# A change to a kernel

A Trainium2 kernel in raw Bass. Each change is traced through the code before it is run; then its result is given, and at the end why.

## The inputs

From the reference program:

~~~python
kernel_name = 'mk_hybrid_d4_jaxref_r8_7088c0'
~~~

The reference program's inputs, by name, type and shape:

~~~text
L0_attn_a_x: float32 [4, 512, 128]
L0_attn_a_c_attn_w: float32 [384, 128]
L0_attn_a_c_attn_b: float32 [384]
L0_attn_a_q2l_w: float32 [32, 8]
L0_attn_a_q2l_b: float32 [32]
L0_attn_a_kv2l_w: float32 [32, 8]
L0_attn_a_kv2l_b: float32 [32]
L0_attn_a_l2o_w: float32 [8, 32]
L0_attn_a_l2o_b: float32 [8]
L0_attn_a_wqk_w: float32 [32, 32]
L0_attn_a_wqk_b: float32 [32]
L0_attn_a_cproj_w: float32 [128, 128]
L0_attn_a_cproj_b: float32 [128]
L0_attn_b_w_qkv: float32 [384, 128]
L0_attn_b_w_fc: float32 [128, 128]
L0_attn_b_b_fc: float32 [128]
L0_attn_b_gamma: float32 [128]
L0_attn_b_beta: float32 [128]
L0_ffn_Wg: float32 [128, 8]
L0_ffn_W1: float32 [8, 128, 176]
L0_ffn_W2: float32 [8, 128, 176]
L0_ffn_W3: float32 [8, 176, 128]
L0_ffn_Ws1: float32 [128, 352]
L0_ffn_Ws2: float32 [128, 352]
L0_ffn_Ws3: float32 [352, 128]
L1_attn_a_norm_w: float32 [128]
L1_attn_a_a: float32 [16, 64, 64]
L1_attn_a_b: float32 [16, 8, 64]
L1_attn_a_c: float32 [16, 64, 8]
L1_attn_a_skip: float32 [16, 8]
L1_attn_a_w_out: float32 [128, 128]
L1_attn_a_b_out: float32 [128]
L1_attn_b_Wqkv: float32 [384, 128]
L1_attn_b_bqkv: float32 [384]
L1_attn_b_Wproj: float32 [128, 128]
L1_attn_b_bproj: float32 [128]
L1_attn_b_scale: float32 []
L1_ffn_router_weight: float32 [16, 128]
L1_ffn_e_bias: float32 [16]
L1_ffn_gate_w: float32 [16, 64, 128]
L1_ffn_up_w: float32 [16, 64, 128]
L1_ffn_down_w: float32 [16, 128, 64]
L1_ffn_sh_gate_w: float32 [128, 128]
L1_ffn_sh_up_w: float32 [128, 128]
L1_ffn_sh_down_w: float32 [128, 128]
L2_attn_a_in_proj_w: float32 [512, 128]
L2_attn_a_conv_w: float32 [256, 4]
L2_attn_a_conv_b: float32 [256]
L2_attn_a_x_proj_w: float32 [96, 256]
L2_attn_a_dt_proj_w: float32 [256, 64]
L2_attn_a_dt_proj_b: float32 [256]
L2_attn_a_A_log: float32 [256, 16]
L2_attn_a_D: float32 [256]
L2_attn_a_out_proj_w: float32 [128, 256]
L2_attn_b_in_proj_w: float32 [512, 128]
L2_attn_b_conv_w: float32 [256, 4]
L2_attn_b_conv_b: float32 [256]
L2_attn_b_x1_proj_w: float32 [40, 256]
L2_attn_b_dt1_proj_w: float32 [256, 8]
L2_attn_b_dt1_proj_b: float32 [256]
L2_attn_b_A1_log: float32 [256, 16]
L2_attn_b_D1: float32 [256]
L2_attn_b_x2_proj_w: float32 [40, 256]
L2_attn_b_dt2_proj_w: float32 [256, 8]
L2_attn_b_dt2_proj_b: float32 [256]
L2_attn_b_A2_log: float32 [256, 16]
L2_attn_b_D2: float32 [256]
L2_attn_b_out_proj_w: float32 [128, 256]
L2_ffn_w1_w: float32 [512, 128]
L2_ffn_w1_s: float32 [512]
L2_ffn_w2_w: float32 [512, 128]
L2_ffn_w2_s: float32 [512]
L2_ffn_h1_w: float32 [512, 512]
L2_ffn_h1_s: float32 [512]
L2_ffn_h2_w: float32 [512, 512]
L2_ffn_h2_s: float32 [512]
L2_ffn_w3_w: float32 [128, 512]
L2_ffn_w3_s: float32 [128]
L3_attn_a_Wq: float32 [256, 128]
L3_attn_a_Wk: float32 [256, 128]
L3_attn_a_Wv: float32 [256, 128]
L3_attn_a_Wo: float32 [128, 256]
L3_attn_b_Wk: float32 [128, 128]
L3_attn_b_Wv: float32 [128, 128]
L3_attn_b_Wr: float32 [128, 128]
L3_attn_b_Wo: float32 [128, 128]
L3_attn_b_time_decay: float32 [128]
L3_attn_b_time_first: float32 [128]
L3_ffn_phi_w: float32 [2048, 128]
L3_ffn_phi_b: float32 [2048]
L3_ffn_expert_w: float32 [64, 128, 128]
L3_ffn_expert_b: float32 [64, 128]
~~~

## The kernel

This version passes the check below. Parts that the changes do not touch are left out, as marked.

~~~python
from contextlib import ExitStack, contextmanager
import numpy as np
import concourse.bass as bass
from concourse import mybir
F32 = mybir.dt.float32
BF16 = mybir.dt.bfloat16
F16 = mybir.dt.float16
U32 = mybir.dt.uint32
ALU = mybir.AluOpType
ACT = mybir.ActivationFunctionType
AX = mybir.AxisListType
P = 128
BATCH, TIME = 4, 512
TOKENS = BATCH * TIME
CHUNK = 512
CHUNKS = TOKENS // CHUNK
TILES = TOKENS // P
QT = CHUNK // P
# ... lines 19 to 28 left out
def stage(g, semaphores):
    nc = g.nc
    g.count += 1
    n = g.count
    with ExitStack() as ctx:
        def sb(name, shape, dtype=F32):
            return ctx.enter_context(nc.sbuf_tensor(f"{name}_{n}", shape, dtype))
        sems = [nc.alloc_semaphore(f"{name}_{n}") for name in semaphores.split()]
        if g.spent:
            nc.clear_and_free_semaphores(g.spent)
        yield sb, sems
        g.spent = sems
# ... lines 41 to 45 left out
def fixed(tensor, j):
    return tensor[:, j * CHUNK:(j + 1) * CHUNK]
class InnerNorm:
    SEMAPHORES = "n_centred n_squared n_var n_logged n_rstd n_normed"
    def __init__(self, g, sems, centre, var, sq, rstd, arrived=None):
        self.g, self.centre, self.var, self.sq, self.rstd, self.arrived = g, centre, var, sq, rstd, arrived
        self.centred, self.squared, self.var_ready, self.logged, self.rstd_ready, self.normed = sems
# ... lines 53 to 63 left out
    def tensor(self, pe, first=0, last=CHUNKS):
# ... lines 65 to 70 left out
    def scalar(self, act, first=0, last=CHUNKS):
# ... lines 72 to 92 left out
def latent_attention(g):
    nc, bank, w = g.nc, g.bank, g.w["l0a"]
    HEADS, HD, LAT, GROUPS, STEP = 16, 8, 32, 4, 4
    ITEMS = STEP * QT
    TURNS = CHUNKS * GROUPS
    RING, VALUES, FIRST = 12, 3, 1
# ... lines 99 to 101 left out
    with stage(g, InnerNorm.SEMAPHORES + " table_cast qkv_ready qkv_kept lat_ready turned roped qk_ready x_kept q1_kept k1_kept rest_ready k2_kept q2_kept low_kept "
# ... lines 103 to 118 left out
        rest = sb("a_rest", [P, 2, CHUNK])
# ... lines 120 to 125 left out
        own = sb("a_own", [P, VALUES, QT, STEP, 32])
# ... lines 127 to 147 left out
        with nc.Block() as block:
            @block.tensor
            def _(pe):
# ... lines 151 to 228 left out
                def weigh(q):
# ... lines 230 to 235 left out
                    for j in range(STEP):
                        mm = nc.tensor.matmul(VSUM[32 * j:32 * j + 32, to], own[:, m % VALUES, kt, j, :],
                                              pt[:, (q * STEP + j) % RING, to], start=(kt == 0), stop=(kt == QT - 1),
                                              skip_group_check=True)
# ... lines 240 to 411 left out
            def _(pool):
# ... lines 413 to 427 left out
                for q in range(TURNS * QT):
                    kt, first = q % QT, q * STEP % RING
# ... lines 430 to 449 left out
            def _(dve):
# ... lines 451 to 471 left out
                def third(i, m):
# ... lines 473 to 475 left out
                    nc.vector.tensor_tensor((kp, qp)[i][:, m % 2, 2, :], rest[:, i, :], (kp, qp)[i][:, m % 2, 1, :],
                                            ALU.subtract).then_inc(low_kept, 1)
# ... lines 478 to 484 left out
                def maximum(p, m):
                    j, qt = p // QT, p % QT
                    dve.wait_ge(score_ready, m * ITEMS + p + 1)
# ... lines 488 to 492 left out
                    if p == ITEMS - 1:
                        dve.wait_ge(max_ready, (m + 1) * ITEMS)
                        nc.vector.tensor_copy(mx[:, :, STEP:2 * STEP], mx[:, :, 0:STEP]).then_inc(max_twice, 1)
                def place_maxima(m):
                    dve.wait_ge(hi_kept, m + 1)
                    nc.vector.scalar_tensor_tensor(out=qs1[MAXIMA, m % GROUPS, :, :],
# ... lines 499 to 501 left out
                                                   op0=ALU.mult, op1=ALU.subtract).then_inc(m_placed, 1)
# ... lines 503 to 505 left out
                def add_out(c):
                    dve.wait_ge(out_ready, c + 1)
                    dve.wait_ge(biased, c + 1)
                    nc.vector.tensor_tensor(fixed(g.resid, c), fixed(g.resid, c), bank[4], ALU.add).then_inc(resid_done, 1)
                norm.vector(dve, 0)
                dve.wait_ge(g.loaded["l0a"], 16)
# ... lines 512 to 529 left out
                dve.wait_ge(g.loaded["c32"], 16)
# ... lines 531 to 535 left out
                for m in range(TURNS):
# ... lines 537 to 565 left out
                    if m < CHUNKS:
                        nc.vector.tensor_scalar(fixed(g.resid, m), fixed(g.resid, m), w["cproj_b"], None, ALU.add).then_inc(biased, 1)
                divide(TURNS - 1)
                add_out(CHUNKS - 1)
def chosen(nc, link, sb, name, values, pick, width):
    top = sb(f"{name}_top", [P, TILES, 8])
    rest = sb(f"{name}_rest", [P, TILES, width])
# ... lines 573 to 576 left out
    for t in range(TILES):
        last = nc.vector.match_replace(rest[:, t, :], top[:, t, :], values[:, t, :], HIGHEST)
    link(last)
    link(nc.vector.tensor_tensor(rest[:], rest[:], values, ALU.not_equal))
    return top, rest
def linked(dve, step, between):
# ... lines 583 to 588 left out
    def skip():
        count[0] += 1
    return link, skip
class TopTwoRouter:
    pack, squash, experts = "l0f", ACT.Copy, 8
    shared, routed, width = (11, 12, 13), tuple(range(11)), 176
    LAG, AHEAD, LOGITS_AT, SQUASH_AT, EXP_AT, TURN_AT, KEEP_AT = 15, 2, 1, 1, 5, 9, 9
# ... lines 596 to 601 left out
    def vector(self, nc, dve, step, sb, scores, weights, between):
        link, skip = linked(dve, step, between)
# ... lines 604 to 606 left out
        link(nc.vector.tensor_tensor(self.e[:], scores[:], top[:, :, 0:1].broadcast_to(wide), ALU.subtract))
        dve.wait_ge(step, 6)
        skip()
# ... lines 610 to 612 left out
        return nc.vector.tensor_tensor(weights, picked[:], den[:].unsqueeze(2).broadcast_to(wide), ALU.mult)
class GroupedRouter:
    pack, squash, experts = "l1f", ACT.Sigmoid, 16
    shared, routed, width = (8,), tuple(range(8)), 64
    LAG, AHEAD, LOGITS_AT, SQUASH_AT, EXP_AT, TURN_AT, KEEP_AT = 24, 2, 1, 1, None, 17, 17
# ... lines 618 to 623 left out
    def vector(self, nc, dve, step, sb, scores, weights, between):
        link, _ = linked(dve, step, between)
        wide = [P, TILES, 16]
        biased = sb("r_biased", wide)
# ... lines 628 to 636 left out
        link(tt(biased[:], scores[:], self.g.w["l1f"]["e_bias"].unsqueeze(1).broadcast_to(wide), ALU.add))
        pairs = biased[:].rearrange("p t (q a) -> p t q a", a=2)
# ... lines 639 to 648 left out
        link(tt(quads(biased), quads(biased), g1[:, :, 0:4].unsqueeze(3).broadcast_to([P, TILES, 4, 4]),
                ALU.mult))
        _, hot = chosen(nc, link, sb, "r_e", biased[:], 4, 16)
# ... lines 652 to 656 left out
        return tt(weights, weights, total[:].unsqueeze(2).broadcast_to(wide), ALU.mult)
def gated_experts(g, router):
    nc, bank, w = g.nc, g.bank, g.w[router.pack]
# ... lines 660 to 663 left out
    RING, SLOTS, PIECES = LAG + 3, 12, 2 * 16
    LOGITS, TURNED = bank[6], bank[7]
    def pieces(m):
        edges = [k * router.width for k in range(experts) if m * P < k * router.width < (m + 1) * P]
        cut = edges[0] if edges else m * P + P // 2
        return [(0, cut - m * P, m * P // router.width), (cut - m * P, P, cut // router.width)]
    def routed_before(i):
        return i // EACH * ROUTED + max(0, i % EACH - SHARED)
    with stage(g, InnerNorm.SEMAPHORES + " gate_ready up_ready gated product_done weighed down_done resid_done cleared logit_ready "
                  "score_kept step weight_ready turned turn_kept stored " + " ".join(f"spread{k}" for k in range(SLOTS))) as (sb, sems):
        (gate_ready, up_ready, gated, product_done, weighed, down_done, resid_done, cleared, logit_ready, score_kept, step,
         weight_ready, turned, turn_kept, stored) = sems[6:21]
        spread_in = sems[21:]
        wide = nc.dram_tensor(f"f_wide_{g.count}", (CHUNKS, 32, CHUNK), F32).ap()
        gate = sb("f_gate", [P, 2, CHUNK])
        hid = sb("f_hid", [P, RING, CHUNK])
        norm = InnerNorm(g, sems[:6], bank[0:4], bank[4:6], hid[:, RING - 2 * CHUNKS:RING - CHUNKS, :], hid[:, RING - CHUNKS:RING, :])
# ... lines 681 to 685 left out
        with nc.Block() as block:
            @block.tensor
            def _(pe):
# ... lines 689 to 702 left out
                def down(i):
                    c, k = i // EACH, i % EACH
                    m = order[k]
                    if k == 0 and c < 2:
                        pe.wait_ge(norm.logged, CHUNKS)
                    elif k == 0:
                        pe.wait_ge(resid_done, c - 1)
# ... lines 710 to 713 left out
                    nc.tensor.matmul(bank[4 + c % 2], w["down"][:, m * P:(m + 1) * P], hid[:, i % RING, :],
# ... lines 715 to 722 left out
                def turn():
                    pe.wait_ge(weight_ready, 1)
                    for t in range(TILES):
                        at = slice(32 * (t // QT), 32 * (t // QT) + 32)
# ... lines 727 to 730 left out
                pe.wait_ge(g.loaded[router.pack], 16)
# ... lines 732 to 761 left out
            def _(dve):
                def product(i):
                    dve.wait_ge(up_ready, i + 1)
                    dve.wait_ge(gated, i + 1)
                    if i >= RING:
                        dve.wait_ge(down_done, i - RING + 1)
                    nc.vector.tensor_tensor(hid[:, i % RING, :], gate[:, i % 2, :], bank[i % 2 * 2 + 1],
                                            ALU.mult).then_inc(product_done, 1)
                def weigh(i):
# ... lines 771 to 773 left out
                    nc.vector.tensor_tensor(hid[:, i % RING, :], hid[:, i % RING, :], share[:, n % SLOTS, :],
                                            ALU.mult).then_inc(weighed, 1)
                def add(c):
                    dve.wait_ge(down_done, (c + 1) * EACH)
                    nc.vector.tensor_tensor(fixed(g.resid, c), fixed(g.resid, c), bank[4 + c % 2], ALU.add).then_inc(resid_done, 1)
# ... lines 779 to 797 left out
            def _(sp):
# ... lines 799 to 803 left out
                for n in range(CHUNKS * ROUTED):
                    if n >= SLOTS:
                        sp.wait_ge(weighed, n - SLOTS + 1)
                    for low, high, e in pieces(router.routed[n % ROUTED]):
                        sp.dma_start(share[low:high, n % SLOTS, :], wide[n // ROUTED, e:e + 1, :].broadcast_to([high - low, CHUNK])
# ... lines 809 to 813 left out
def plain_attention(g):
    nc, bank, w = g.nc, g.bank, g.w["l0b"]
    SCALE = P ** -0.5
    Q, K, V, H = bank[0], bank[1], bank[2], bank[3]
    with stage(g, InnerNorm.SEMAPHORES + " q_ready k_ready v_ready q_kept k_kept vsum_ready score_ready max_ready negated exp_ready "
                  "sum_inv row_ready diag_ready spread_ready fc_ready fc_kept scaled h_ready centred squared var_ready logged "
                  "rstd_ready normed resid_done") as (sb, sems):
        (q_ready, k_ready, v_ready, q_kept, k_kept, vsum_ready, score_ready, max_ready, negated, exp_ready, sum_inv, row_ready,
         diag_ready, spread_ready, fc_ready, fc_kept, scaled, h_ready, centred, squared, var_ready, logged, rstd_ready, normed,
         resid_done) = sems[6:]
        norm = InnerNorm(g, sems[:6], bank[0:4], bank[4:6], sb("n_sq", [P, CHUNKS, CHUNK]), sb("n_rs", [P, CHUNKS, CHUNK]))
# ... lines 825 to 834 left out
        part = sb("p_part", [P, CHUNK])
# ... lines 836 to 839 left out
        with nc.Block() as block:
            @block.tensor
            def _(pe):
                def queries(b):
# ... lines 844 to 846 left out
                    if b >= 2:
                        pe.wait_ge(scaled, b - 1)
# ... lines 849 to 854 left out
                def values(b):
# ... lines 856 to 858 left out
                    if b >= 2:
                        pe.wait_ge(logged, b - 1)
                    nc.tensor.matmul(V, w["wqkv"][:, 2 * P:3 * P], fixed(g.normed, b), start=True, stop=True).then_inc(v_ready, 1)
                def scores(b):
                    pe.wait_ge(q_kept, b + 1)
                    pe.wait_ge(k_kept, b + 1)
                    if b == 0:
                        pe.wait_ge(norm.logged, CHUNKS)
# ... lines 867 to 887 left out
                def mean(b):
                    pe.wait_ge(squared, b + 1)
# ... lines 890 to 892 left out
                pe.wait_ge(g.loaded["l0b"], 16)
# ... lines 894 to 914 left out
            def _(act):
                def log(b):
# ... lines 917 to 919 left out
                    nc.scalar.activation(rstd[:, :], V, ACT.Ln, bias=g.eps5).then_inc(logged, 1)
                def root(b):
                    act.wait_ge(logged, b + 1)
# ... lines 923 to 929 left out
                def square(b):
# ... lines 931 to 933 left out
                    nc.scalar.activation(sq[:, :], H, ACT.Square).then_inc(squared, 1)
# ... lines 935 to 958 left out
            def _(dve):
# ... lines 960 to 969 left out
                def finish(b):
                    dve.wait_ge(rstd_ready, b + 1)
                    nc.vector.scalar_tensor_tensor(out=t[:, :], in0=H, scalar=w["gamma"], in1=rstd[:, :],
                                                   op0=ALU.mult, op1=ALU.mult).then_inc(normed, 1)
                    dve.wait_ge(normed, b + 1)
                    nc.vector.scalar_tensor_tensor(out=fixed(g.resid, b), in0=t[:, :], scalar=w["beta"], in1=fixed(g.resid, b),
                                                   op0=ALU.add, op1=ALU.add).then_inc(resid_done, 1)
                def hidden(b):
                    dve.wait_ge(spread_ready, b + 1)
                    dve.wait_ge(fc_kept, b + 1)
                    nc.vector.tensor_scalar(part[:, :], Q, fc[:, b:b + 1], w["b_fc"], ALU.mult, ALU.add).then_inc(scaled, 1)
                    dve.wait_ge(scaled, b + 1)
                    if b:
                        dve.wait_ge(centred, b)
                    nc.vector.tensor_tensor(h[:, :], part[:, :], fixed(g.normed, b), ALU.add).then_inc(h_ready, 1)
                for c in range(CHUNKS):
                    norm.vector(dve, c)
                for b in range(CHUNKS + 2):
                    if 1 <= b <= CHUNKS:
                        rows(b - 1)
                    if b >= 2:
                        finish(b - 2)
                    if b < CHUNKS:
                        dve.wait_ge(v_ready, b + 1)
                        nc.vector.tensor_reduce(vsum[:, b:b + 1], V, AX.X, ALU.add).then_inc(vsum_ready, 1)
                    if 1 <= b <= CHUNKS:
                        hidden(b - 1)
                    if b < CHUNKS:
                        for qt in range(QT):
                            n = b * QT + qt + 1
                            dve.wait_ge(score_ready, n)
                            nc.vector.tensor_reduce(mx[:, b, qt:qt + 1], bank[4 + qt], AX.X, ALU.max).then_inc(max_ready, 1)
                            dve.wait_ge(max_ready, n)
# ... lines 1003 to 1035 stand in the diff
                def mean_square(j):
                    pe.wait_ge(squared, j + 1)
                    if j >= 2:
                        pe.wait_ge(logged, j - 1)
                    nc.tensor.matmul(bank[6 + j % 2], g.mean_of, fixed(sq, j), start=True, stop=True).then_inc(ms_ready, 1)
                norm.tensor(pe, 0, 3)
                mean_square(0)
                norm.tensor(pe, 3, 4)
                for j in range(1, CHUNKS):
# ... lines 1045 to 1060 stand in the diff
                    product(1, 0)
# ... lines 1062 to 1095 stand in the diff
            @block.sync
            def _(sp):
                if g.fetch:
                    g.fetch(sp)
            @block.scalar
            def _(act):
                def invert(j):
                    act.wait_ge(ms_ready, j + 1)
                    nc.scalar.activation(fixed(rms, j), bank[6 + j % 2], ACT.Ln, bias=g.eps4).then_inc(logged, 1)
                    act.wait_ge(logged, j + 1)
                    nc.scalar.activation(fixed(rms, j), fixed(rms, j), ACT.Exp, scale=-0.5).then_inc(rms_ready, 1)
                act.wait_ge(g.loaded["l1a"], 16)
                nc.scalar.activation(at[:, :], w["a"], ACT.Tanh).then_inc(weights_bounded, 1)
                norm.scalar(act, 0, 3)
                invert(0)
                norm.scalar(act, 3, 4)
# ... lines 1112 to 1142 stand in the diff
                def square(j):
                    norm.vector(dve, j)
                    dve.wait_ge(norm.normed, j + 1)
# ... lines 1146 to 1154 stand in the diff
                dve.wait_ge(a1_kept, 1)
                nc.vector.scalar_tensor_tensor(out=a_part[1], in0=at[:, :], scalar=RAISED, in1=a_part[0],
                                               op0=ALU.mult, op1=ALU.subtract).then_inc(a_split, 1)
                for j in range(3):
                    square(j)
                scale(0)
# ... lines 1161 to 1180 stand in the diff
                add_input(1)
                for j in range(CHUNKS):
                    if j >= 2:
                        add_input(j)
                    dve.wait_ge(out_ready, j + 1)
                    dve.wait_ge(biased, j + 1)
                    nc.vector.scalar_tensor_tensor(out=fixed(g.resid, j), in0=bank[j][:, :], scalar=w["b_out"],
                                                   in1=fixed(g.resid, j), op0=ALU.add, op1=ALU.add).then_inc(resid_done, 1)
def cumulative_attention(g):
    nc, bank, w = g.nc, g.bank, g.w["l1b"]
    EPS, TINY = 1e-3, 1e-30
    HOME = ((6, 7, 0), (1, 2, 3))
    DEN, OUT = bank[4], bank[5]
    with stage(g, InnerNorm.SEMAPHORES + " set_up shifts_ready falls_ready proj_ready shifted lowered exp_ready v_kept raised_k raised_q kv_done ksum "
                  "kvsum weighed den_ready logged inverted numer y_ready out_ready resid_done") as (sb, sems):
        (set_up, shifts_ready, falls_ready, proj_ready, shifted, lowered, exp_ready, v_kept, raised_k, raised_q, kv_done, ksum, kvsum, weighed, den_ready,
         logged, inverted, numer, y_ready, out_ready, resid_done) = sems[6:]
        norm = InnerNorm(g, sems[:6], bank[0:4], bank[4:6], sb("n_sq", [P, CHUNKS, CHUNK]), sb("n_rs", [P, CHUNKS, CHUNK]))
        one = sb("c_one", [P, CHUNK])
        tiny = sb("c_tiny", [P, 1])
        fall = sb("c_fall", [P, 1])
        shift = sb("c_shift", [P, 2])
        drop = sb("c_drop", [P, 2])
        t = sb("c_t", [P, 2, 2, CHUNK])
        e = sb("c_e", [P, 2, 2, CHUNK])
        qk = sb("c_qk", [P, 2, CHUNK])
        v = sb("c_v", [P, 2, CHUNK])
        kv = sb("c_kv", [P, CHUNK])
        kc = sb("c_kc", [P, CHUNK])
        kvc = sb("c_kvc", [P, CHUNK])
# ... lines 1211 to 1214 left out
        with nc.Block() as block:
            @block.tensor
            def _(pe):
# ... lines 1218 to 1231 left out
                def denominator(b):
                    pe.wait_ge(weighed, b + 1)
                    if b == 0:
                        pe.wait_ge(norm.logged, CHUNKS)
                    else:
                        pe.wait_ge(logged, b)
                    nc.tensor.matmul(DEN, g.same8, r[:, :], start=True, stop=True).then_inc(den_ready, 1)
                def project_out(b):
                    pe.wait_ge(y_ready, b + 1)
                    if b:
                        pe.wait_ge(resid_done, b)
                    nc.tensor.matmul(OUT, w["wproj"], y[:, :], start=True, stop=True).then_inc(out_ready, 1)
                norm.tensor(pe)
                pe.wait_ge(g.loaded["l1b"], 16)
# ... lines 1246 to 1259 left out
            def _(act):
# ... lines 1261 to 1275 left out
                def invert(b):
# ... lines 1277 to 1279 left out
                    nc.scalar.activation(inv[:, :], DEN, ACT.Ln, bias=tiny[:, 0:1]).then_inc(logged, 1)
                    act.wait_ge(logged, b + 1)
                    nc.scalar.activation(inv[:, :], inv[:, :], ACT.Exp, scale=-1.0).then_inc(inverted, 1)
                norm.scalar(act)
                act.wait_ge(g.loaded["l1b"], 16)
# ... lines 1285 to 1302 left out
            def _(dve):
                dve.wait_ge(g.loaded["l1b"], 16)
# ... lines 1305 to 1316 left out
                def add(b):
                    dve.wait_ge(out_ready, b + 1)
                    nc.vector.scalar_tensor_tensor(out=fixed(g.resid, b), in0=OUT, scalar=w["bproj"], in1=fixed(g.resid, b),
                                                   op0=ALU.add, op1=ALU.add).then_inc(resid_done, 1)
# ... lines 1321 to 1343 left out
def scans_and_dense(g):
    nc, bank = g.nc, g.bank
# ... lines 1346 to 1348 left out
    STEPS, SLOTS = TURNS * N, 2 * N
# ... lines 1350 to 1354 left out
    FIRST = 3
# ... lines 1356 to 1396 left out
    def pre_rounds(t):
        found = {}
        if prepares(t):
            j = conv_job(t)
            found |= {("centre", j): 2 + late(t), ("mean", j): 4 + late(t), ("conv", j, 0): 8 + late(t), ("conv", j, 1): 11 + late(t),
                      ("parts", t + 1): 16 + late(t), ("rate", t + 1): rate_slot(t)}
        elif t + 1 < TURNS:
            found |= {("parts", t + 1): 0, ("rate", t + 1): 9}
# ... lines 1405 to 1412 left out
    def place(d, o):
        return DENSE_AT[d] + o + 4 * sum(p <= o for p in PAUSES[d])
    dense_slot = {place(d, o): (d, o) for d in range(HIDDEN) for o in range(ROW)}
# ... lines 1416 to 1418 left out
    spare_rounds = {(d, name): place(d, o) for d in range(HIDDEN) for name, o in starts.items()}
    spare_rounds |= {("back", j, half): at for at, (j, half) in back_slot.items()}
    spare_at = {name: k for k, name in enumerate(sorted(spare_rounds, key=spare_rounds.get) + [("back", JOBS - 1, 0), ("back", JOBS - 1, 1)])}
    with stage(g, InnerNorm.SEMAPHORES + " tables_cast decay_ready negated through_ready minus_ready taps_ready turned_over conv_ready conv_kept z_there z_kept "
# ... lines 1423 to 1426 left out
                  + " ".join([f"b_in{k}" for k in range(B_RING)] + [f"c_in{k}" for k in range(C_RING)])) as (sb, sems):
        (tables_cast, decay_ready, negated, through_ready, minus_ready, taps_ready, turned_over, conv_ready, conv_kept, z_there, z_kept,
# ... lines 1429 to 1431 left out
         t_centred, t_squared, t_var, t_logged, t_rstd, t_normed, t_gate, t_gated, t_up, t_product, t_act, t_acted, t_out, t_resid) = sems[6:68]
        b_in, c_in = sems[68:68 + B_RING], sems[68 + B_RING:]
        wide = nc.dram_tensor(f"s_wide_{g.count}", (TURNS, 32, CHUNK), F32).ap()
        decay = sb("s_decay", [P, 3, 2 * N])
        skip = sb("s_skip", [P, 2, 2])
# ... lines 1437 to 1455 left out
        norm = InnerNorm(g, sems[:6], bank[4:8], bank[2:4], dbu[:, 0:4, 0, :], dbu[:, 0:4, 1, :])
# ... lines 1457 to 1476 left out
        def both(t):
            return t.unsqueeze(1).broadcast_to([P, 2, CHUNK])
        def bc_rows(t):
            first = 64 if t < CHUNKS else 32
            return PRE[first:first + 32, :]
# ... lines 1482 to 1485 left out
        with nc.Block() as block:
            @block.tensor
            def _(pe):
# ... lines 1489 to 1518 left out
                def parts(t):
                    w, r, rank, width = weights_of(t)
                    j = job_of(t)
                    open_pre(("parts", t))
# ... lines 1523 to 1529 left out
                def mid(t):
                    pe.wait_ge(hi_kept, t + 1)
                    nc.tensor.matmul(bc_rows(t), neg[0:32, 0:32], bc[0:32, t % 2, :],
                                     start=False, stop=True, skip_group_check=True).then_inc(mid_ready, 1)
                def lo(t):
                    pe.wait_ge(mid_kept, t + 1)
                    nc.tensor.matmul(bc_rows(t), neg[0:64, 32:64], bc[0:64, t % 2, :],
                                     start=False, stop=True, skip_group_check=True).then_inc(lo_ready, 1)
# ... lines 1538 to 1577 left out
                def chain(t, s):
                    if prepares(t):
# ... lines 1580 to 1588 left out
                        if at == 16:
                            parts(t + 1)
# ... lines 1591 to 1594 left out
                    elif t + 1 < TURNS:
                        j = conv_job(t)
                        if s == 0:
                            parts(t + 1)
# ... lines 1599 to 1612 left out
                def turn_back(j, half):
# ... lines 1614 to 1616 left out
                    nc.tensor.matmul(SPARE, through[:, j // CHUNKS, half, :], u[:, j % U_RING, half, :],
                                     start=True, stop=True, skip_group_check=True)
                    for q in range(QT):
                        mm = nc.tensor.matmul(SPARE[:, q * P:(q + 1) * P], y[:, half, q * P:(q + 1) * P], g.ident, is_transpose=True,
                                              start=False, stop=True, skip_group_check=True)
# ... lines 1622 to 1634 left out
                def dense(d, o):
# ... lines 1636 to 1644 left out
                    if 6 <= o < 14 and o % 2 == 0:
                        m = (o - 6) // 2
                        open_spare((d, ("gate", m)))
                        if m == 0:
                            pe.wait_ge(g.loaded["l2f"], 16)
# ... lines 1650 to 1674 left out
                def pick_c(s):
                    t, n = divmod(s, N)
                    if n == 1 and t:
                        pe.wait_ge(pre_free, pre_at[("parts", t)] + 1)
# ... lines 1679 to 2203 left out
def unit_attention(g):
    nc, bank, w = g.nc, g.bank, g.w["l3a"]
    HEADS, HD = 4, 64
    PAIRS = 2 * QT
    LAST = CHUNKS * PAIRS
    with stage(g, InnerNorm.SEMAPHORES + " proj_ready v_ready lowered exp_ready raised squared ss_ready rooted logged inv_ready unit_ready "
# ... lines 2210 to 2221 left out
        def place(s):
            b, k = divmod(s, PAIRS)
            return b, k // QT, k % QT
        with nc.Block() as block:
# ... lines 2226 to 2319 left out
            def _(act):
# ... lines 2321 to 2331 left out
                def invert(b, p):
                    if b >= CHUNKS:
                        return
                    part = e[:, 2 * p:2 * p + 2, :]
# ... lines 2336 to 2374 left out
            def _(pool):
                nc.gpsimd.memset(vw[:, :, :, :, HD:2 * HD], 1.0).then_inc(ones_set, 1)
                pool.wait_ge(g.loaded["l3f"], 16)
                whole, part = g.w["l3f"]["phi_b"], g.bias_parts
# ... lines 2379 to 2389 left out
            def _(dve):
# ... lines 2391 to 2403 left out
                def unit(b, p):
                    if b >= CHUNKS:
                        return
                    part = qk[:, b % 2, 2 * p:2 * p + 2, :]
# ... lines 2408 to 2461 left out
    nc, bank, w = g.nc, g.bank, g.w["l3b"]
# ... lines 2463 to 2562 left out
def soft_experts(g):
    nc, bank, w = g.nc, g.bank, g.w["l3f"]
    SLOTS, EXPERTS, SLOT = 2048, 64, 32
# ... lines 2566 to 2570 left out
    with ExitStack() as ctx:
        yt = ctx.enter_context(nc.sbuf_tensor(f"x_yt_{g.count}", [P, STILES, P], F32))
        with stage(g, InnerNorm.SEMAPHORES + " turned xt_kept logit_ready max_ready lowered raw_kept exp_ready "
# ... lines 2574 to 2582 left out
            UNIT = 2
            UNITS = TILES // UNIT
            WIDTH = UNIT * P
            spare = sb("x_spare", [P, UNIT, SLOTS])
            xt = spare[:, 0, :].rearrange("p (t c) -> p t c", c=P)
# ... lines 2588 to 2615 left out
            def part(n, c):
# ... lines 2617 to 2625 left out
            with nc.Block() as block:
                @block.tensor
                def _(pe):
# ... lines 2629 to 2640 left out
                    def shift(n, c):
                        pe.wait_ge(max_ready, n * PARTS + c + 1)
                        nc.tensor.matmul(by_expert(logit(n, c)), minus, most(n, c), start=False, stop=True,
                                         skip_group_check=True).then_inc(shifted, 1)
                    def add_tile(n, c):
# ... lines 2646 to 2649 left out
                        nc.tensor.matmul(bank[SUMS + c], xt[:, n, :], part(n, c), start=(n == 0), stop=(n == TILES - 1),
                                         skip_group_check=True).then_inc(added, 1)
# ... lines 2652 to 2714 left out
                    for j in range(PARTS):
# ... lines 2716 to 2719 left out
                        for i in range(4 * j, 4 * j + 4):
                            at = slice(i % 4 * P, (i % 4 + 1) * P)
                            for q in range(4):
                                n = 4 * i + q
                                mm = nc.tensor.matmul(bank[Y[j]][SLOT * q:SLOT * (q + 1), at], z[:, n * SLOT:(n + 1) * SLOT],
                                                      w["expert_w"][:, n * P:(n + 1) * P], start=False, stop=True,
                                                      skip_group_check=True)
# ... lines 2727 to 2846 left out
                def _(dve):
# ... lines 2848 to 2907 left out
                    for u in range(UNITS):
                        dve.wait_ge(weighed, u + 1)
                        first = (u - 1) * UNIT if u else TILES - UNIT
# ... lines 2911 to 2913 left out
                def _(sp):
# ... lines 2915 to 2919 left out
                    for u in range(1, UNITS):
# ... lines 2921 to 2930 left out
                        first = (u - 1) * UNIT
# ... lines 2932 to 2965 left out
def weight_parts(a):
    cos, sin = rotary()
    parts = {}
# ... lines 2969 to 3055 left out
def build(nc, args, places, first=0, last=99):
    g = Core(nc)
    with ExitStack() as ctx:
        def sb(name, shape, dtype=F32):
            return ctx.enter_context(nc.sbuf_tensor(name, shape, dtype))
        g.resid = sb("resid", [P, TOKENS])
        g.normed = sb("normed", [P, TOKENS])
# ... lines 3063 to 3065 left out
        g.bank = [psum[:, i, :] for i in range(8)]
        g.banks = Banks(psum)
        g.loaded, g.w = {}, {}
        widths = {k: sum(c for _, _, c in v.values()) for k, v in places.items()}
        def place_weights(blocks, sb):
            for k in blocks:
                tensors[k] = sb(f"w_{k}", [P, widths[k]])[:, :]
                g.w[k] = {name: tensors[k][0:r, o:o + c] for name, (r, o, c) in places[k].items()}
                g.loaded[k] = nc.alloc_semaphore(f"loaded_{k}")
# ... lines 3075 to 3080 left out
        g.ident_bf, g.before, g.ones3 = (cbf[n] for n in ("ident", "before", "ones3"))
# ... lines 3082 to 3092 left out
        g.loaded["l0a_first"] = nc.alloc_semaphore("loaded_l0a_first")
# ... lines 3094 to 3135 left out
        for part, blocks in ((slice(0, 1), ("l0a",)), (slice(1, 4), ("l0f", "l0b")),
# ... lines 3137 to 3139 left out
                place_weights(["l1a"], lambda name, shape: longer.enter_context(nc.sbuf_tensor(name, shape, F32)))
            with ExitStack() as turn:
                place_weights([k for k in blocks if k not in tensors],
                              lambda name, shape: turn.enter_context(nc.sbuf_tensor(name, shape, F32)))
                if "l0a" in blocks:
                    g.wide = turn.enter_context(nc.sbuf_tensor("c_wide", [P, widths["cbf"]], F32))[:, :]
# ... lines 3146 to 3149 left out
                if "l3f" in blocks:
                    g.bias_parts = turn.enter_context(nc.sbuf_tensor("bias_parts", [96, 2048], BF16))
# ... lines 3152 to 3175 left out
    for k, parts in every.items():
# ... lines 3177 to 3201 left out
~~~

## The check

Each version is built for the chip and then run in the instruction-level simulator with its race detector on. The run must end, and the outputs must be finite and agree with the reference within bounds. A version can fail by a data race, a semaphore race, a deadlock, NaN or inf, wrong values, a read of memory that it has not written, or a refusal by the build. The simulator fills memory that was never written with NaN and refuses most reads of bytes that still belong to an earlier tile.

## Change 1, to the kernel above

~~~diff
--- before.py
+++ after.py
@@ -1003,33 +1003,38 @@
                             nc.vector.tensor_scalar(neg[:, b, qt:qt + 1], mx[:, b, qt:qt + 1], -SCALE, None, ALU.mult).then_inc(negated, 1)
 def recurrent_heads(g):
     nc, bank, w = g.nc, g.bank, g.w["l1a"]
-    PAIRS, S, BLOCK = 8, 64, 8
+    PAIRS, BLOCK = 8, 32
     GROUP = PAIRS // 2
     WIDTH = GROUP * BATCH
-    BLOCKS, SPAN, PIECE = TIME // BLOCK, 128, 32
-    RAISED = 2.0 ** 15
-    LAY_AT = (1, 3)
-    MIX_AT = tuple(s for s in range(PIECE) if s % BLOCK in (5, 7))
-    with stage(g, InnerNorm.SEMAPHORES + " weights_bounded a1_kept a_split b_raised squared ms_ready logged rms_ready x_ready "
-                  "laid_free laid drive0 drive1 state0 state1 first0 first1 rest0 rest1 mix_ready mix_kept "
-                  "out_ready biased resid_done") as (sb, sems):
-        (weights_bounded, a1_kept, a_split, b_raised, squared, ms_ready, logged, rms_ready, x_ready,
-         laid_free, laid, drive0, drive1, state0, state1, first0, first1, rest0, rest1, mix_ready, mix_kept,
-         out_ready, biased, resid_done) = sems[6:]
+    BLOCKS, SPAN, RING = TIME // BLOCK, 128, 64
+    RAISED, X_RAISED = 2.0 ** 15, 2.0 ** 12
+    PRODUCTS = ((0, 0), (0, 1), (1, 0), (1, 1), (2, 0))
+    ITEMS = PAIRS * len(PRODUCTS)
+    with stage(g, InnerNorm.SEMAPHORES + " weights_bounded a1_kept a_split b_raised b1_kept b_rest b2_kept b_rest2 b3_kept b_spread "
+                  "c1_kept c_rest c2_kept c_rest2 c_split squared ms_ready logged rms_ready x_ready x1_kept x_split scaled laid "
+                  "drive0 drive1 state0 state1 first0 first1 rest0 rest1 mix_ready mix_kept out_ready biased resid_done") as (sb, sems):
+        (weights_bounded, a1_kept, a_split, b_raised, b1_kept, b_rest, b2_kept, b_rest2, b3_kept, b_spread,
+         c1_kept, c_rest, c2_kept, c_rest2, c_split, squared, ms_ready, logged, rms_ready, x_ready, x1_kept, x_split, scaled, laid,
+         drive0, drive1, state0, state1, first0, first1, rest0, rest1, mix_ready, mix_kept, out_ready, biased, resid_done) = sems[6:]
         drive, state, first, rest = (drive0, drive1), (state0, state1), (first0, first1), (rest0, rest1)
         at = sb("h_at", [P, PAIRS * P])
         parts = sb("h_parts", [P, 2, PAIRS, P], F16)
+        b_cut = sb("h_bcut", [P, 3, P], BF16)
+        b_parts = sb("h_bparts", [P, 3, PAIRS, P], BF16)
+        b_left = sb("h_bleft", [P, P])
+        c_parts = sb("h_cparts", [P, 3, PAIRS * P], BF16)
+        c_left = sb("h_cleft", [P, PAIRS * P])
         sq = sb("h_sq", [P, TOKENS])
         rms = sb("h_rms", [P, TOKENS])
         xt = sb("h_xt", [P, TIME, BATCH])
-        lay = sb("h_lay", [P, 2, 2, BLOCK, WIDTH])
-        now = sb("h_now", [P, 2, 2, WIDTH], F16)
-        hist = sb("h_hist", [P, TIME, 2, WIDTH])
+        x_parts = sb("h_xparts", [P, 2, TIME, BATCH], F16)
+        now = sb("h_now", [P, 2, WIDTH])
+        ring = sb("h_ring", [P, RING, 2, 2, WIDTH], F16)
         mix = sb("h_mix", [P, BATCH, TIME])
-        early = hist[:].rearrange("p t g c -> p (t g c)").rearrange("p (k j c) -> p k j c", j=CHUNKS, c=CHUNK)
+        early = sb("h_early", [P, 2, CHUNKS, CHUNK])
         norm = InnerNorm(g, sems[:6], bank[0:4], bank[4:6], early[:, 0], early[:, 1])
         def columns_of(blk, grp):
-            return bank[2 * (blk % 2) + grp][:, 0:BLOCK * WIDTH].rearrange("p (s c) -> p s c", c=WIDTH)
+            return bank[2 * (blk % 2) + grp].rearrange("p (s c) -> p s c", c=WIDTH)
         with nc.Block() as block:
             @block.tensor
             def _(pe):
@@ -1045,16 +1050,32 @@
                     mean_square(j)
                 pe.wait_ge(g.loaded["l1a"], 16)
                 pe.wait_ge(norm.normed, CHUNKS)
-                def lay_inputs(blk, grp):
-                    pe.wait_ge(laid, blk + 1)
-                    nc.tensor.matmul(columns_of(blk, grp), w["b"], lay[:, blk % 2, grp, :, :],
-                                     start=True, stop=True).then_inc(laid_free, 1)
+                def input_item(blk, n):
+                    p, (part, cut) = n // len(PRODUCTS), PRODUCTS[n % len(PRODUCTS)]
+                    if n == 0:
+                        pe.wait_ge(x_split, blk + 1)
+                    mm = nc.tensor.matmul(columns_of(blk, p // GROUP)[:, :, p % GROUP * BATCH:(p % GROUP + 1) * BATCH],
+                                          b_parts[:, part, p, :], x_parts[:, cut, blk * BLOCK:(blk + 1) * BLOCK, :],
+                                          start=(n % (ITEMS // 2) == 0), stop=True, skip_group_check=True)
+                    if n == ITEMS - 1:
+                        mm.then_inc(laid, 1)
+                def mix_item(blk, n):
+                    p, (part, cut) = n // len(PRODUCTS), PRODUCTS[n % len(PRODUCTS)]
+                    if n == 0 and blk == 0:
+                        pe.wait_ge(c_split, 1)
+                    grp, col, per = p // GROUP, p % GROUP * BATCH, SPAN // BLOCK
+                    first_slot = blk * BLOCK % RING
+                    mm = nc.tensor.matmul(bank[4 + blk // per][:, blk % per * BLOCK * BATCH:(blk % per + 1) * BLOCK * BATCH],
+                                          c_parts[:, part, p * P:(p + 1) * P], ring[:, first_slot:first_slot + BLOCK, grp, cut, col:col + BATCH],
+                                          start=(n == 0), stop=(n == ITEMS - 1), skip_group_check=True)
+                    if n == ITEMS - 1:
+                        mm.then_inc(mix_ready, 1)
                 def advance(i, grp):
                     here = columns_of(i // BLOCK, grp)[:, i % BLOCK, :]
                     def product(part, cut):
                         for p in range(GROUP):
                             cols = slice(BATCH * p, BATCH * p + BATCH)
-                            mm = nc.tensor.matmul(here[:, cols], parts[:, part, GROUP * grp + p, :], now[:, grp, cut, cols],
+                            mm = nc.tensor.matmul(here[:, cols], parts[:, part, GROUP * grp + p, :], ring[:, (i - 1) % RING, grp, cut, cols],
                                                   start=False, stop=True, skip_group_check=True)
                         return mm
                     pe.wait_ge(first[grp], i)
@@ -1062,34 +1083,27 @@
                     product(0, 0)
                     pe.wait_ge(rest[grp], i)
                     product(0, 1).then_inc(drive[grp], 1)
-                def mix_in(piece, n):
-                    grp, col = n // GROUP, n % GROUP * BATCH
-                    at, per = piece * PIECE, SPAN // PIECE
-                    mm = nc.tensor.matmul(bank[4 + piece // per][:, piece % per * PIECE * BATCH:(piece % per + 1) * PIECE * BATCH],
-                                          w["c"][:, n * P:(n + 1) * P], hist[:, at:at + PIECE, grp, col:col + BATCH],
-                                          start=(n == 0), stop=(n == PAIRS - 1))
-                    if n == PAIRS - 1:
-                        mm.then_inc(mix_ready, 1)
-                pe.wait_ge(b_raised, 1)
-                for grp in range(2):
-                    lay_inputs(0, grp)
+                pe.wait_ge(b_spread, 1)
+                for n in range(ITEMS):
+                    input_item(0, n)
                 pe.wait_ge(a_split, 1)
                 for i in range(TIME):
                     blk, s = divmod(i, BLOCK)
-                    piece, place = divmod(i, PIECE)
                     for grp in range(2):
                         if i:
                             advance(i, grp)
-                    if s in LAY_AT and blk + 1 < BLOCKS:
-                        lay_inputs(blk + 1, LAY_AT.index(s))
-                    if piece and place in MIX_AT:
-                        mix_in(piece - 1, MIX_AT.index(place))
+                    for n in range(ITEMS * s // BLOCK, ITEMS * (s + 1) // BLOCK):
+                        if blk + 1 < BLOCKS:
+                            input_item(blk + 1, n)
+                        if blk:
+                            mix_item(blk - 1, n)
                 warm(nc, g, bank[0], 4)
                 for grp in range(2):
-                    pe.wait_ge(state[grp], TIME)
-                for n in range(PAIRS):
-                    mix_in(TIME // PIECE - 1, n)
+                    pe.wait_ge(rest[grp], TIME)
+                for n in range(ITEMS):
+                    mix_item(BLOCKS - 1, n)
                 warm(nc, g, bank[0], 4)
+                pe.wait_ge(scaled, 2)
                 pe.wait_ge(mix_kept, TIME // SPAN)
                 for j in range(CHUNKS):
                     nc.tensor.matmul(bank[j][:, :], w["out"], mix[:, j, :], start=True, stop=True).then_inc(out_ready, 1)
@@ -1112,31 +1126,53 @@
                 for j in range(1, CHUNKS):
                     invert(j)
                 nc.scalar.preload_act_table_set("exp_and_others")
-                act.wait_ge(x_ready, CHUNKS)
-                act.wait_ge(laid_free, 2)
+                act.wait_ge(laid, 1)
                 for i in range(TIME):
                     blk, s = divmod(i, BLOCK)
                     for grp in range(2):
                         if i:
                             act.wait_ge(drive[grp], i)
-                        nc.scalar.activation(hist[:, i, grp, :], columns_of(blk, grp)[:, s, :], ACT.Tanh,
+                        nc.scalar.activation(now[:, grp, :], columns_of(blk, grp)[:, s, :], ACT.Tanh,
                                              scale=RAISED ** -2).then_inc(state[grp], 1)
             @block.gpsimd
             def _(pool):
-                def put(blk):
-                    if blk >= 2:
-                        pool.wait_ge(laid_free, 2 * (blk - 1))
-                    x = xt[:, blk * BLOCK:(blk + 1) * BLOCK, :]
-                    for grp in range(2):
-                        own = g.pair_of[:, GROUP * grp:GROUP * grp + GROUP]
-                        done = nc.gpsimd.tensor_tensor(
-                            lay[:, blk % 2, grp, :, :].rearrange("p s (a b) -> p s a b", b=BATCH),
-                            own.unsqueeze(1).unsqueeze(3).broadcast_to([P, BLOCK, GROUP, BATCH]),
-                            x.unsqueeze(2).broadcast_to([P, BLOCK, GROUP, BATCH]), ALU.mult)
-                    done.then_inc(laid, 1)
-                pool.wait_ge(x_ready, CHUNKS)
-                for blk in range(BLOCKS):
-                    put(blk)
+                pool.wait_ge(g.loaded["l1a"], 16)
+                nc.gpsimd.tensor_scalar(w["b"], w["b"], w["norm_w"], RAISED * RAISED / X_RAISED, ALU.mult, ALU.mult).then_inc(b_raised, 1)
+                pool.wait_ge(b_raised, 1)
+                nc.gpsimd.tensor_copy(b_cut[:, 0, :], w["b"]).then_inc(b1_kept, 1)
+                pool.wait_ge(b1_kept, 1)
+                nc.gpsimd.tensor_tensor(b_left[:, :], w["b"], b_cut[:, 0, :], ALU.subtract).then_inc(b_rest, 1)
+                pool.wait_ge(b_rest, 1)
+                nc.gpsimd.tensor_copy(b_cut[:, 1, :], b_left[:, :]).then_inc(b2_kept, 1)
+                pool.wait_ge(b2_kept, 1)
+                nc.gpsimd.tensor_tensor(b_left[:, :], b_left[:, :], b_cut[:, 1, :], ALU.subtract).then_inc(b_rest2, 1)
+                pool.wait_ge(b_rest2, 1)
+                nc.gpsimd.tensor_copy(b_cut[:, 2, :], b_left[:, :]).then_inc(b3_kept, 1)
+                pool.wait_ge(b3_kept, 1)
+                for k in range(3):
+                    done = nc.gpsimd.tensor_tensor(b_parts[:, k], b_cut[:, k, :].unsqueeze(1).broadcast_to([P, PAIRS, P]),
+                                                   g.pair_of[:, 0:PAIRS].unsqueeze(2).broadcast_to([P, PAIRS, P]), ALU.mult)
+                done.then_inc(b_spread, 1)
+                def cut_inputs(blk):
+                    steps = slice(blk * BLOCK, (blk + 1) * BLOCK)
+                    nc.gpsimd.tensor_scalar(x_parts[:, 0, steps, :], xt[:, steps, :], X_RAISED, None, ALU.mult).then_inc(x1_kept, 1)
+                    pool.wait_ge(x1_kept, blk + 1)
+                    nc.gpsimd.scalar_tensor_tensor(out=x_parts[:, 1, steps, :], in0=xt[:, steps, :], scalar=X_RAISED, in1=x_parts[:, 0, steps, :],
+                                                   op0=ALU.mult, op1=ALU.subtract).then_inc(x_split, 1)
+                pool.wait_ge(x_split, 1)
+                cut_inputs(1)
+                nc.gpsimd.tensor_copy(c_parts[:, 0, :], w["c"]).then_inc(c1_kept, 1)
+                pool.wait_ge(c1_kept, 1)
+                nc.gpsimd.tensor_tensor(c_left[:, :], w["c"], c_parts[:, 0, :], ALU.subtract).then_inc(c_rest, 1)
+                pool.wait_ge(c_rest, 1)
+                nc.gpsimd.tensor_copy(c_parts[:, 1, :], c_left[:, :]).then_inc(c2_kept, 1)
+                pool.wait_ge(c2_kept, 1)
+                nc.gpsimd.tensor_tensor(c_left[:, :], c_left[:, :], c_parts[:, 1, :], ALU.subtract).then_inc(c_rest2, 1)
+                pool.wait_ge(c_rest2, 1)
+                nc.gpsimd.tensor_copy(c_parts[:, 2, :], c_left[:, :]).then_inc(c_split, 1)
+                for blk in range(2, BLOCKS):
+                    cut_inputs(blk)
+                nc.gpsimd.tensor_scalar(w["out"], w["out"], 1.0 / RAISED, None, ALU.mult).then_inc(scaled, 1)
             @block.vector
             def _(dve):
                 dve.wait_ge(g.loaded["l1a"], 16)
@@ -1146,9 +1182,8 @@
                     nc.vector.tensor_tensor(fixed(sq, j), fixed(g.normed, j), fixed(g.normed, j), ALU.mult).then_inc(squared, 1)
                 def scale(j):
                     dve.wait_ge(rms_ready, j + 1)
-                    nc.vector.scalar_tensor_tensor(out=xt[:, :, j], in0=fixed(g.normed, j), scalar=w["norm_w"],
-                                                   in1=fixed(rms, j), op0=ALU.mult, op1=ALU.mult).then_inc(x_ready, 1)
-                nc.vector.tensor_scalar(w["b"], w["b"], RAISED * RAISED, None, ALU.mult).then_inc(b_raised, 1)
+                    nc.vector.tensor_tensor(xt[:, :, j], fixed(g.normed, j), fixed(rms, j), ALU.mult).then_inc(x_ready, 1)
+                nc.vector.tensor_scalar(w["skip"], w["skip"], w["norm_w"], RAISED, ALU.mult, ALU.mult).then_inc(scaled, 1)
                 a_part = [parts[:, q, :, :].rearrange("p a t -> p (a t)") for q in range(2)]
                 dve.wait_ge(weights_bounded, 1)
                 nc.vector.tensor_scalar(a_part[0], at[:, :], RAISED, None, ALU.mult).then_inc(a1_kept, 1)
@@ -1161,20 +1196,25 @@
                 square(3)
                 for j in range(1, CHUNKS):
                     scale(j)
-                for i in range(TIME - 1):
+                dve.wait_ge(x_ready, CHUNKS)
+                nc.vector.tensor_scalar(x_parts[:, 0, 0:BLOCK, :], xt[:, 0:BLOCK, :], X_RAISED, None, ALU.mult).then_inc(x1_kept, 1)
+                dve.wait_ge(x1_kept, 1)
+                nc.vector.scalar_tensor_tensor(out=x_parts[:, 1, 0:BLOCK, :], in0=xt[:, 0:BLOCK, :], scalar=X_RAISED, in1=x_parts[:, 0, 0:BLOCK, :],
+                                               op0=ALU.mult, op1=ALU.subtract).then_inc(x_split, 1)
+                for i in range(TIME):
                     for grp in range(2):
                         dve.wait_ge(state[grp], i + 1)
-                        nc.vector.tensor_scalar(now[:, grp, 0, :], hist[:, i, grp, :], RAISED, None, ALU.mult).then_inc(first[grp], 1)
+                        nc.vector.tensor_scalar(ring[:, i % RING, grp, 0, :], now[:, grp, :], RAISED, None, ALU.mult).then_inc(first[grp], 1)
                         dve.wait_ge(first[grp], i + 1)
-                        nc.vector.scalar_tensor_tensor(out=now[:, grp, 1, :], in0=hist[:, i, grp, :], scalar=RAISED, in1=now[:, grp, 0, :],
-                                                       op0=ALU.mult, op1=ALU.subtract).then_inc(rest[grp], 1)
+                        nc.vector.scalar_tensor_tensor(out=ring[:, i % RING, grp, 1, :], in0=now[:, grp, :], scalar=RAISED,
+                                                       in1=ring[:, i % RING, grp, 0, :], op0=ALU.mult, op1=ALU.subtract).then_inc(rest[grp], 1)
                 def add_input(j):
                     nc.vector.tensor_tensor(fixed(g.resid, j), fixed(g.resid, j), fixed(g.normed, j), ALU.add).then_inc(biased, 1)
                 for c in range(TIME // SPAN):
                     at_span = slice(c * SPAN, (c + 1) * SPAN)
                     if c == TIME // SPAN - 1:
                         add_input(0)
-                    dve.wait_ge(mix_ready, (c + 1) * SPAN // PIECE)
+                    dve.wait_ge(mix_ready, (c + 1) * SPAN // BLOCK)
                     nc.vector.scalar_tensor_tensor(
                         out=mix[:, :, at_span].rearrange("p b t -> p t b"), in0=xt[:, at_span, :], scalar=w["skip"],
                         in1=bank[4 + c][:, :].rearrange("p (t b) -> p t b", b=BATCH), op0=ALU.mult, op1=ALU.add).then_inc(mix_kept, 1)
~~~

### Trace

1. The diff in order.
 - Constants: BLOCK 8 to 32, RING 64, X_RAISED 2^12, PRODUCTS (5), ITEMS 40.
 - Semaphores: a new list, with `laid_free` gone and `x_split`, `x1_kept`, `scaled` and the `b*`/`c*` chains (beyond `b_raised`) added.
 - Buffers: `lay` and `hist` removed. `b_cut`, `b_parts`, `b_left`, `c_parts`, `c_left`, `x_parts`, `ring` and `early` added; `now` becomes F32.
 - PE: `input_item` (banks 0-3), `mix_item` (banks 4-7), `advance` reading `ring`, new tail waits.
 - ACT: waits `laid`, writes `now`.
 - Pool: splits `b`, `x`, `c`, and scales `out`.
 - DVE: scales `skip`, `xt` loses norm_w, x block 0 is cut, ring writes run for all 512 steps, and the `mix_ready` wait uses BLOCK for PIECE.

2. Names and space. The string and the tuple run in the same order from weights_bounded to resid_done, 37 names after the six norm ones. Added per partition: 768 + 6144 + 512 + 6144 + 4096 + 8192 + 8192 + 16384 = 50432 bytes. Removed: `hist` 65536 and `lay` 2048; `now` stays at 128 bytes. The stage shrinks.

3. Shapes. WIDTH is 16, so BLOCK*WIDTH = 512 fp32, exactly one bank. `input_item` writes [P, 32, 4] from a moving [P, 32, 4]. `mix_item` writes 128 columns at `blk % 4 * 128` of bank 4 + blk // 4: blk 0 gives bank 4 from 0, blk 15 gives bank 7 from 384. All in bounds.

4. PSUM bits: does a start clear a live sum? Items 0 and 20 carry start, one per group bank. The Trainium skill (PSUM) says first_mm clears the whole bank's bits and later matmuls overwrite where a bit is clear. Item 0 writes p=0's columns; items 1-4 add; item 5 finds p=1's columns clear and overwrites. `advance` comes only after all 40 items on the same queue. In `mix_item`, n=0 starts per block; earlier blocks' columns in that bank are finished and keep their data. Nothing live is lost.

5. Is a bank refilled while ACT reads it? During blk=1, item 0 of blk 2 goes to bank 0, last read by ACT at i=31. At i=32 both `advance` calls wait `first[grp]` >= 32, which follows state 32 (step 31) on both groups. At s=0, range(0, 1) runs after those waits. At s=31, range(38, 40) ends the items. Current step columns sit in banks 2 and 3, so ACT reads do not meet the refill.

6. First fill. Banks 0 and 1 held norm centres; PE waits `norm.normed` CHUNKS, then `b_spread` and `x_split` >= 1. ACT's removed `x_ready` and `laid_free` waits are replaced by `laid` >= 1, raised by item 39, behind `x_split`. Item 39 is last in PE order, and the matmuls complete in order by the skill's TensorE page, so both groups are filled.

7. `now`: can ACT overwrite it early? ACT at i waits drive >= i; PE raises that after waiting `rest[grp]` >= i, and `rest` number i is DVE's second read of step i-1. Both reads are done. DVE's `ring` second write waits `first[grp]` >= i+1 before reading the first part.

8. Ring reuse. Step i=64 writes slot 0, whose block 0 is read by `mix_item(0, ...)` throughout blk 1, i = 32 to 63. DVE's write at 64 needs state 65, hence drive 64, a matmul issued after the last mix item of block 0. In-order completion closes the WAR. For the reverse direction, `mix_item(0, 0)` at i=32 follows `rest[grp]` >= 32 on both groups, so slots 0-31 have both cuts. At the tail `rest[grp]` >= 512 precedes block 15, and DVE's loop now goes to TIME, so 512 is reached.

9. Shared semaphores. `x1_kept` and `x_split` are incremented by DVE once, then by Pool. Could Pool meet `dve.wait_ge(x1_kept, 1)`? Pool's first cut follows `x_split` >= 1, which DVE raises after that wait. Pool waits blk+1: 2 for blk 1, 16 for blk 15. PE waits blk+1 in the same order. `scaled` has one DVE and one Pool increment and the only wait is for 2, so both must land.

10. Pool chain. After `w["b"]`, the three `b_cut` copies and the `b_left` rewrites each wait on the preceding Pool result. Only the third spread raises `b_spread`; each core does its share of instructions in sequence, so all-core completion of the last covers the two before. The `c` chain is likewise linked and PE waits `c_split` before block 0's mix. Does that stall the run? Pool waits only on `loaded`, DVE's single `x_split` and itself; DVE reaches that without `c`. PE's wait for `x_split` 2 needs only Pool's first cut. No cycle.

11. `w["skip"]` is written by DVE early and read by DVE at the mix with no direct wait. DVE waits `mix_ready` >= 4 first, which descends from `first`, raised by DVE instructions after the skip write on its strict FIFO. That orders it. `w["out"]` is read by PE only after `scaled` 2.

12. Values. `b` carries 2^30/2^12 = 2^18 and x 2^12, making 2^30; `a` and state carry 2^15 each, also 2^30; tanh scales by 2^-30. norm_w moves from x to `b`'s rows (the contraction partitions) and to `skip`. Mix is 2^15 too large in both terms and `out` divides it. Does fp16 overflow? An RMS-normalised element over 128 is at most about 11.32, times 4096 about 46400, under 65504. State at 32768 fits. Three bf16 parts by two fp16 parts drop only terms near 2^-24.

13. Output reads. DVE waits 4, 8, 12, 16 on `mix_ready`; while it reads bank 4, PE writes bank 7. At c=3 all 16 are in. The `warm` calls use bank 0, last read in block 14; block 15 uses banks 2 and 3. The out matmuls follow `mix_kept` 4.

14. Legality. Pool operands are all SBUF. bf16 stationary with fp16 moving is a new pairing, and `scalar_tensor_tensor` on Pool is new among printed lines; the Trainium skill does not say that either is refused. `g.pair_of` was already read by Pool; its load lines are left out.

15. The riskiest new access is DVE overwriting a ring half that PE is mixing; the drive/state chain with PE's in-order matmuls closes it. No fault follows from the printed lines; the remaining doubt is builder acceptance of the new operand forms. The forecast is a pass.

Verdict before the run: it passes the check (chance of passing: 80 in 100).

### Result

The version was refused by the build.

~~~text
ValueError: I-26005: Engine Pool is invalid for TensorScalarPtr instruction. Must be DVE. A scalar_tensor_tensor runs only on the Vector engine (DVE), and the compiler refuses the program. Use nc.vector.scalar_tensor_tensor
  line 3194, in build: layer(g)
  line 1137, in recurrent_heads: @block.gpsimd
  line 1163, in _: cut_inputs(1)
  line 1160, in cut_inputs: nc.gpsimd.scalar_tensor_tensor(out=x_parts[:, 1, steps, :], in0=xt[:, steps, :], scalar=X_RAISED, in1=x_parts[:, 0, steps, :],
~~~

## Trying a fix

The build message says that engine Pool is invalid for a TensorScalarPtr instruction and that scalar_tensor_tensor runs only on DVE. Its path runs through `cut_inputs(1)` in the gpsimd block to `nc.gpsimd.scalar_tensor_tensor`, which change 1 added to form `xt * X_RAISED - x_parts[:, 0]` for blocks 1 to 15. Step 14 met this form and let it pass. No other printed Pool line uses it. A repair can give Pool the same residue without a fused multiply and subtract. Storing `xt` already raised by 2^12, in DVE's `scale`, leaves Pool a copy and a plain subtract and needs no extra buffer or semaphore. Both cuts of block 0 then drop their factor as well, and `skip` must carry RAISED / X_RAISED, because DVE multiplies it by `xt` in the mix.

~~~diff
--- before.py
+++ after.py
@@ -1156,8 +1156,7 @@
                 def cut_inputs(blk):
                     steps = slice(blk * BLOCK, (blk + 1) * BLOCK)
-                    nc.gpsimd.tensor_scalar(x_parts[:, 0, steps, :], xt[:, steps, :], X_RAISED, None, ALU.mult).then_inc(x1_kept, 1)
+                    nc.gpsimd.tensor_copy(x_parts[:, 0, steps, :], xt[:, steps, :]).then_inc(x1_kept, 1)
                     pool.wait_ge(x1_kept, blk + 1)
-                    nc.gpsimd.scalar_tensor_tensor(out=x_parts[:, 1, steps, :], in0=xt[:, steps, :], scalar=X_RAISED, in1=x_parts[:, 0, steps, :],
-                                                   op0=ALU.mult, op1=ALU.subtract).then_inc(x_split, 1)
+                    nc.gpsimd.tensor_tensor(x_parts[:, 1, steps, :], xt[:, steps, :], x_parts[:, 0, steps, :], ALU.subtract).then_inc(x_split, 1)
                 pool.wait_ge(x_split, 1)
                 cut_inputs(1)
@@ -1183,6 +1182,7 @@
                 def scale(j):
                     dve.wait_ge(rms_ready, j + 1)
-                    nc.vector.tensor_tensor(xt[:, :, j], fixed(g.normed, j), fixed(rms, j), ALU.mult).then_inc(x_ready, 1)
-                nc.vector.tensor_scalar(w["skip"], w["skip"], w["norm_w"], RAISED, ALU.mult, ALU.mult).then_inc(scaled, 1)
+                    nc.vector.scalar_tensor_tensor(out=xt[:, :, j], in0=fixed(g.normed, j), scalar=X_RAISED,
+                                                   in1=fixed(rms, j), op0=ALU.mult, op1=ALU.mult).then_inc(x_ready, 1)
+                nc.vector.tensor_scalar(w["skip"], w["skip"], w["norm_w"], RAISED / X_RAISED, ALU.mult, ALU.mult).then_inc(scaled, 1)
                 a_part = [parts[:, q, :, :].rearrange("p a t -> p (a t)") for q in range(2)]
                 dve.wait_ge(weights_bounded, 1)
@@ -1198,8 +1198,7 @@
                     scale(j)
                 dve.wait_ge(x_ready, CHUNKS)
-                nc.vector.tensor_scalar(x_parts[:, 0, 0:BLOCK, :], xt[:, 0:BLOCK, :], X_RAISED, None, ALU.mult).then_inc(x1_kept, 1)
+                nc.vector.tensor_copy(x_parts[:, 0, 0:BLOCK, :], xt[:, 0:BLOCK, :]).then_inc(x1_kept, 1)
                 dve.wait_ge(x1_kept, 1)
-                nc.vector.scalar_tensor_tensor(out=x_parts[:, 1, 0:BLOCK, :], in0=xt[:, 0:BLOCK, :], scalar=X_RAISED, in1=x_parts[:, 0, 0:BLOCK, :],
-                                               op0=ALU.mult, op1=ALU.subtract).then_inc(x_split, 1)
+                nc.vector.tensor_tensor(x_parts[:, 1, 0:BLOCK, :], xt[:, 0:BLOCK, :], x_parts[:, 0, 0:BLOCK, :], ALU.subtract).then_inc(x_split, 1)
                 for i in range(TIME):
                     for grp in range(2):
~~~

Pool keeps only copies, tensor_scalar and tensor_tensor forms, and the remaining scalar_tensor_tensor calls are on DVE. The factor 2^12 is a power of two, so the parts keep their values, and `skip` times `xt` still carries 2^15. All counts and waits stay as they were, and no space is added. The remaining risk is a fault that the build stop hid, such as the bf16 by fp16 products or a race, since no version with this change has yet run. Chance of passing: 82 in 100.

The patched version passed the check.

The run confirms that the build accepts the copy and plain subtract on Pool and that the outputs still agree; the patched version was not run on a chip. The patch cures the fault for the check. Pool keeps its cuts of blocks 1 to 15, and no wait is added. A scaled temporary on Pool would be another place to mend. The hunks were tested only together, so the need for each one is not proven singly.

## Why change 1 failed

The rule that decides the case comes from the build: the Vector engine alone may issue `scalar_tensor_tensor`, whatever its operands. Before the change this stage kept to it. Its Pool body issued only `tensor_tensor`, and the fused multiply and subtract that split the state stood in the DVE body. The change put the same split, of `xt`, on Pool for blocks 1 to 15 and so left that protection.

On a chip. The build refuses this version, so no program exists and nothing reaches a chip.

The trace in hindsight. Step 14 went wrong. It saw that "`scalar_tensor_tensor` on Pool is new among printed lines" and took the lack of a known refusal as permission. Step 15 kept the point only as a remaining doubt and forecast a pass.

The printed code pointed the other way. Every `scalar_tensor_tensor` in the unchanged printed lines, in `place_maxima`, `finish`, the `a_part` split, the mix and the residual adds, is on `nc.vector`. That does not prove the rule, but no printed line supported this instruction on Pool.

Step 3 holds: each block's mix columns start at `blk % 4 * 128` and cover 128 of the bank's 512. In step 12, raised x goes to fp16 near 46400, which fits. The failing version never ran, so its result says nothing of the ordering in steps 5 to 11; the patched version keeps those waits and counts, and its run reported no race or deadlock. The other pairing doubted in step 14, bf16 stationary with fp16 moving, stands in the patched version, which passed.

To carry over. When a change moves work to Pool, check each new instruction kind against the engines that accept it: per this message, `scalar_tensor_tensor` belongs to the Vector engine alone, and a form that every unchanged printed line issues on `nc.vector` should count as a suspect until shown legal.
